# A change to a kernel

A Trainium2 kernel in raw Bass. Each change is traced through the code before it is run; then its result is given, and at the end why.

## The inputs

From the reference program:

~~~python
kernel_name = 'mk_flamingo_gated_d2_seqx_r4_6a0ac6'
~~~

The reference program's inputs, by name, type and shape:

~~~text
x: float32 [8, 512, 256]
ctx_1024: float32 [8, 512, 256]
mask_Bx1xS2_if1: int32 [8, 1, 512]
g_xattn: float32 [2]
g_ffn: float32 [2]
L0_xattn_wq: float32 [256, 256]
L0_xattn_bq: float32 [256]
L0_xattn_wk: float32 [256, 256]
L0_xattn_bk: float32 [256]
L0_xattn_wv: float32 [256, 256]
L0_xattn_bv: float32 [256]
L0_xattn_wo: float32 [256, 256]
L0_xattn_bo: float32 [256]
L0_ffn_wg: float32 [256, 8]
L0_ffn_fc1_w: float32 [8, 1024, 256]
L0_ffn_fc1_b: float32 [8, 1024]
L0_ffn_fc2_w: float32 [8, 1024, 256]
L0_ffn_fc2_b: float32 [8, 256]
L0_ffn_ln_gamma: float32 [256]
L0_ffn_ln_beta: float32 [256]
L1_xattn_q_map: float32 [256, 256]
L1_xattn_k_map: float32 [256, 256]
L1_xattn_v_map: float32 [256, 256]
L1_xattn_output_map: float32 [256, 256]
L1_ffn_weight: float32 [256, 256]
L1_ffn_bias: float32 [256]
~~~

## The kernel

This version passes the check below. Parts that the changes do not touch are left out, as marked.

~~~python
from contextlib import ExitStack
import concourse.bass as bass
from concourse import mybir
F32 = mybir.dt.float32
BF16 = mybir.dt.bfloat16
F32R = mybir.dt.float32r
I32 = mybir.dt.int32
ACT = mybir.ActivationFunctionType
ALU = mybir.AluOpType
AX = mybir.AxisListType
ds = bass.ds
P = 128
B, SEQ, D = 8, 512, 256
TPB = SEQ // P
NT = B * TPB
N = B * SEQ
KD = D // P
H, DH = 16, 16
G, HG = 4, 4
E, FF = 8, 1024
KF = FF // P
CAP = 2 * int(1.25 * ((N + E - 1) // E))
ZROWS = 2 * N // (P * B)
SLOTS = E * CAP // P
CHUNK = 5 * P
NCH = CAP // CHUNK
TILES = CHUNK // P
WIDE = CHUNK // 2
VW = DH + 1
TERM_ROWS = 3 * DH
HALF = P // 2
CENTRE = HALF - 4, HALF + 4
MAX_ROWS = HALF - 2, HALF + 2
# ... lines 34 to 39 left out
class Values:
    def __init__(self, S, l):
        self.ctx = ExitStack()
        self.rows = self.ctx.enter_context(S.nc.sbuf_tensor(f"values{l}", [P, NT, H, VW], F32))
# ... lines 44 to 68 left out
        self.sem, self.k = sem, 0
# ... lines 70 to 72 left out
def build(nc, a, out, stop=99):
    ctx = ExitStack()
    with ctx:
        S = Shared()
        S.nc, S.a, S.out, S.w = nc, a, out, {}
        S.sem = lambda name: ctx.enter_context(nc.semaphore(name))
        S.stage_sems, S.sems_ctx = [], ExitStack()
        def sb(name, shape, dt=F32):
            return ctx.enter_context(nc.sbuf_tensor(name, shape, dt))
# ... lines 82 to 84 left out
        S.X = sb("X", [P, NT, D])
        S.BIG = sb("BIG", [P, NT, D])
        S.ident = sb("ident", [P, P])
        S.identb = sb("identb", [P, P], BF16)
        S.onesb = sb("onesb", [P, P], BF16)
        S.triu = sb("triu", [P, P], BF16)
        S.rank8 = sb("rank8", [P, E])
        S.half = sb("half", [P, TPB])
        S.tg = sb("tg", [P, 4])
        S.w0 = sb("w0", [P, 4, KD, D])
# ... lines 95 to 103 left out
        S.b1T = sb("b1T", [P, E * KF])
        S.idx = sb("idx", [P, 2, NT])
        S.gate = sb("gate", [P, 2, NT])
        S.logit = sb("logit", [P, NT, E])
        S.slot_get = sb("slot_get", [P, SLOTS], I32)
        S.slot_put = sb("slot_put", [P, SLOTS], I32)
        S.amax = sb("amax", [P, B])
        S.wscale, S.wrscale = sb("wscale", [P, 1]), sb("wrscale", [P, 1])
        S.wquant = sb("wquant", [P, KD, D], BF16)
        S.qs = [dram(f"qs{l}", (H, 2, DH, N)) for l in range(2)]
        S.ks = [dram(f"ks{l}", (H, 2, DH, N)) for l in range(2)]
        S.key_centre = [dram(f"key_centre{l}", (8, N)) for l in range(2)]
        S.query_centre = dram("query_centre", (8, SEQ))
        S.outs = [dram(f"outs{l}", (B * G, HG, 32, SEQ)) for l in range(2)]
        S.normed = dram("normed", (N, D))
        S.ytok = dram("ytok", (E * CAP + 2 * N, D))
# ... lines 120 to 125 left out
def scope(S, n):
    ctx = ExitStack()
    nc = S.nc
    return (ctx, lambda name, shape, dt=F32: ctx.enter_context(nc.sbuf_tensor(f"{n}_{name}", shape, dt)),
            lambda name, shape, dt=F32: ctx.enter_context(nc.psum_tensor(f"{n}_{name}", shape, dt)),
            lambda name, keep=False: S.sem(f"{n}_{name}") if keep else stage_sem(S, f"{n}_{name}"))
# ... lines 132 to 135 left out
    for sem in S.stage_sems:
        e.sem_clear(sem)
    S.stage_sems = []
def setup(S):
    nc, a = S.nc, S.a
    ctx, sb, ps, sem = scope(S, "s")
    with ctx:
# ... lines 143 to 151 left out
        pb = ps("pb", [P, E * KF])
        pv = ps("pv", [P, D])
        S.ld_c, S.ld_x = [sem(f"ld_c{j}") for j in range(2)], [sem(f"ld_x{j}") for j in range(3)]
        S.ld_m, S.ld_small = [sem(f"ld_m{j}") for j in range(2)], sem("ld_small")
# ... lines 156 to 158 left out
        with nc.Block() as block:
# ... lines 160 to 179 left out
            def _(e):
# ... lines 181 to 188 left out
                e.iota(S.rank8[:, :], pattern=[[-1, E]], base=E, channel_multiplier=0,
                       allow_small_or_imprecise_dtypes=True).then_inc(idd, 1)
            @block.tensor
            def _(e):
# ... lines 193 to 198 left out
                e.transpose(pb[:, :], b1raw[:, :], S.ident[0:E * KF, 0:E * KF]).then_inc(tr, 1)
# ... lines 200 to 205 left out
            def _(e):
                e.wait_ge(ld_g, 32)
                e.activation(S.tg[:, :], gl[:, :], ACT.Tanh).then_inc(ev, 1)
                for j, w in enumerate(("wq0", "wk0", "wv0", "wo0")):
                    if past(4 * j + 4):
                        e.wait_ge(tr, 4 * j + 4)
                    e.activation(S.w[w][:, :, :], pw[j][:, :, :, :], ACT.Copy, scale=0.25 if w == "wq0" else 1.0).then_inc(ev, 1)
                e.wait_ge(tr, 17)
                e.activation(S.b1T[:, :], pb[:, :], ACT.Copy).then_inc(ev, 1)
# ... lines 215 to 234 left out
def centre_rows(S):
    rows = S.BIG[0:B, 6 * TPB:8 * TPB, :].bitcast(F32R).rearrange("b (n t) d -> b n (t d)", n=4)
    return rows[:, 0:2, :], rows[:, 2, :], rows[:, 3, :]
def mask_buffer(S, b):
    first = 5 * TPB + (b % 2) * KD
    return S.BIG[:, first:first + KD, :].bitcast(I32).rearrange("p t d -> p (t d)")
# ... lines 241 to 244 left out
def load_context(S, e, b, count):
    e.dma_start(context_buffer(S, b), S.a["ctx_1024"][ds(b, 1), :, :].rearrange("o (t p) c -> p (o t) c", p=P)).then_inc(count, 16)
def load_tokens(S, e, b0, b1, count):
    e.dma_start(S.X[:, b0 * TPB:b1 * TPB, :], S.a["x"][b0:b1, :, :].rearrange("b (t p) c -> p (b t) c", p=P)).then_inc(count, 16)
class Norm:
    def __init__(self, S, sb, sem, n="", sets=2):
        self.S, self.sets = S, sets
# ... lines 252 to 295 left out
            e.activation(dst[:, t, :], src[:, t, :], ACT.Identity, bias=self.shift[j][:, t:t + 1],
                         scale=self.rstd[j][:, t:t + 1]).then_inc(self.normed, 1)
    def wait(self, e, b):
        if past((b + 1) * TPB):
            e.wait_ge(self.normed, (b + 1) * TPB)
LOADS = 10
EARLY_GROUPS = 3
UNITS = 2 * TPB
AHEAD = 2 * UNITS - 2
COLS = HG * TPB
BLOCK = 32
class Inputs:
    def __init__(self, S, l):
        self.S, self.l, self.ctx = S, l, ExitStack()
        sb = lambda name, shape, dt=F32: self.ctx.enter_context(S.nc.sbuf_tensor(f"i{l}_{name}", shape, dt))
        self.pairs = [sb(f"qk{j}", [P, 4, SEQ], F32R) for j in range(EARLY_GROUPS)]
# ... lines 312 to 315 left out
        self.nparts = [spare[:, 2 + 2 * j:4 + 2 * j, :].rearrange("p n c -> p (n c)").bitcast(F32R) for j in range(2)]
        self.nT = [spare[:, 6 + 2 * j:8 + 2 * j, :].rearrange("p n c -> p (n c)") for j in range(2)]
        self.room = sb("room", [P, 8, KD * SEQ])
        self.blank = S.sem(f"i{l}_blank")
        self.ld = [S.sem(f"i{l}_ld{j}") for j in range(EARLY_GROUPS)]
        self.stored_k, self.stored_q = ([S.sem(f"i{l}_stored_{x}{j}") for j in range(2)] for x in "kq")
    def part(self, n):
        return self.room[:, n, :].bitcast(F32R).rearrange("p (k t) -> p k t", k=KD)
    def key_parts(self, j):
        return [self.part(2 * j + p) for p in (HI, LO)]
    def query_parts(self, j):
        return [self.part(4 + 2 * j + p) for p in (HI, LO)]
    def clear(self, e, groups=range(EARLY_GROUPS)):
        for j in groups:
            for x in (self.q, self.k):
                e.memset(x[j].bitcast(F32), 0.0).then_inc(self.blank, 1)
# ... lines 332 to 338 left out
    def load_half(self, e, b):
        if 2 <= b < 2 + 2 * EARLY_GROUPS:
# ... lines 341 to 343 left out
def max_products(e, bank, q, k, i):
    t, p = i // 2, i % 2
    for hh in range(2):
        at = slice(HALF * hh, HALF * (hh + 1))
        mm = e.matmul(bank[:, hh, :], q[at, p, t * P:(t + 1) * P], k[at, p, :], start=True, stop=True)
# ... lines 349 to 357 left out
def move_maxima(e, q, nT, count):
    rows = q[MAX_ROWS[0]:MAX_ROWS[1], :, :].bitcast(F32).rearrange("s p (t i c) -> s (p t) i c", i=P // BLOCK, c=BLOCK)
    for i in range(P // BLOCK):
        e.dma_start(rows[:, :, i, :], nT[i * BLOCK:(i + 1) * BLOCK, :]).then_inc(count, 16)
class Ahead:
    def __init__(self, inputs, banks, sem):
        self.inputs, self.banks = inputs, banks
# ... lines 365 to 389 left out
def load_group(S, l, e, n, q, k, count, which):
    b, g = n // G, n % G
    at = slice(b * SEQ, (b + 1) * SEQ)
    lo, hi = CENTRE
    moves = [(k[lo:hi, :, :], S.key_centre[l][:, at].rearrange("s (o t) -> s o t", o=1).broadcast_to([hi - lo, 2, SEQ])),
             (q[lo:hi, :, :], S.query_centre[:, :].rearrange("s (o t) -> s o t", o=1).broadcast_to([hi - lo, 2, SEQ]))]
    for hh in range(2):
        r, heads = FIRST_ROW[hh], slice(g * HG + hh, (g + 1) * HG, 2)
        moves += [(k[r:r + 2 * DH, :, :], S.ks[l][heads, 0:2, :, at].rearrange("h s d t -> (s d) h t")),
                  (q[r + DH:r + 3 * DH, :, :], S.qs[l][heads, 0:2, :, at].rearrange("h s d t -> (s d) h t")),
                  (k[r + 2 * DH:r + 3 * DH, :, :], S.ks[l][heads, 0, :, at].rearrange("h d t -> d h t")),
                  (q[r:r + DH, :, :], S.qs[l][heads, 0, :, at].rearrange("h d t -> d h t"))]
    for m in which:
        out, src = moves[m]
        e.dma_start(out.bitcast(F32), src).then_inc(count, 16)
def dims_first(w, to):
    flat = w.rearrange("p k c -> p (k c)")
    return (flat.rearrange("p (m d h) -> p m d h", d=DH, h=P // DH) if to else
            flat.rearrange("p (m h d) -> p m d h", d=DH, h=P // DH))
def store_part(e, dst, b, s, part, count):
    hpt = P // DH
    for t in range(KD):
        e.dma_start(dst[t * hpt:(t + 1) * hpt, s, :, ds(b * SEQ, SEQ)].rearrange("h d t -> d h t"), part[:, t, :].bitcast(F32)).then_inc(count, 16)
class Projection:
    def __init__(self, sem, name, dst, full, parts, stored, steps=1):
# ... lines 415 to 417 left out
    def cut_high(self, e, b, evictions):
# ... lines 419 to 421 left out
        e.activation(self.parts[b % self.depth][HI], self.full[:, :, :], ACT.Copy).then_inc(self.high, 1)
    def cut_low(self, e, b):
        hi, lo = self.parts[b % self.depth]
        e.wait_ge(self.high, b + 1)
        e.tensor_tensor(lo, self.full[:, :, :], hi, ALU.subtract).then_inc(self.low, 1)
    def store(self, e, b):
        hi, lo = self.parts[b % self.depth]
# ... lines 429 to 431 left out
        store_part(e, self.dst, b, LO, lo, self.stored[b % self.depth])
# ... lines 433 to 440 left out
def project_values(e, out, w, src):
    rows = as_tokens(out)
    for t in range(TPB):
        for k in range(KD):
            for px, pw in PASSES:
                last = e.matmul(rows[:, t, :], src[px][:, k, t * P:(t + 1) * P], w[pw][:, k, :],
# ... lines 447 to 451 left out
def by_head(rows):
    return rows.rearrange("p t (h c) -> p t h c", h=H)
def project(S):
    nc, a = S.nc, S.a
    S.values = values = Values(S, 0)
    S.inputs = inputs = Inputs(S, 0)
    ctx, sb, ps, sem = scope(S, "p")
    with ctx:
        cT = [sb(f"cT{p}", [P, KD, SEQ], F32R) for p in ("hi", "lo")]
        hn = S.BIG[:, 2 * TPB:3 * TPB, :]
        hT = [sb(f"hT{p}", [P, KD, SEQ], F32R) for p in ("hi", "lo")]
# ... lines 463 to 473 left out
        ld_c = [sem(f"ld_c{j}", keep=True) for j in range(2)]
# ... lines 475 to 479 left out
        w = {j: [sb(f"w_{j}_{p}", [P, KD, D], F32R)[:, :, :] for p in ("hi", "lo")] for j in raw}
# ... lines 481 to 487 left out
        with nc.Block() as block:
            @block.sync
            def _(e):
# ... lines 491 to 495 left out
                for l, rows in ((0, mparts), (1, both(mzero))):
                    for r in (0, 6):
                        e.dma_start(S.key_centre[l][r:r + 2, :].rearrange("s (b t) -> b s t", b=B), rows.bitcast(F32)).then_inc(st, 16)
                    for r in (2, 4):
                        e.dma_start(S.key_centre[l][r:r + 2, :].rearrange("s (b t) -> b s t", b=B), both(mone).bitcast(F32)).then_inc(st, 16)
                for r, rows in ((0, mone), (2, mzero), (4, mzero), (6, mone)):
                    e.dma_start(S.query_centre[r:r + 2, :], rows[0:2, :].bitcast(F32)).then_inc(st, 16)
# ... lines 503 to 570 left out
            def _(e):
                e.activation(bq4[:, :], S.w["bq"][:, :], ACT.Copy, scale=0.25).then_inc(one, 1)
                e.wait_ge(one, 1)
                for n, j in enumerate(raw):
                    if j == "v0":
                        e.activation(w[j][HI], raw[j][:, :, :], ACT.Copy).then_inc(whi, 1)
                    else:
                        e.activation(dims_first(w[j][HI], True), dims_first(raw[j][:, :, :], False), ACT.Copy).then_inc(whi, 1)
                def high_context(b):
# ... lines 580 to 582 left out
                    e.activation(cT[HI][:, :, :], pC[:, :, :], ACT.Copy).then_inc(high_c, 1)
                def high_tokens(b):
# ... lines 585 to 587 left out
                    e.activation(hT[HI][:, :, :], pH[:, :, :], ACT.Copy).then_inc(high_h, 1)
# ... lines 589 to 601 left out
                for b in range(B):
# ... lines 603 to 607 left out
                    e.activation(values.of(b), by_head(as_tokens(v0_bank(b))), ACT.Copy).then_inc(v_taken, 1)
# ... lines 609 to 615 left out
            def _(e):
# ... lines 617 to 627 left out
                def low_queries(b):
                    hi, lo = q0.parts[b % 2]
# ... lines 630 to 640 left out
                for n, j in enumerate(raw):
# ... lines 642 to 644 left out
                    else:
                        e.tensor_tensor(dims_first(w[j][LO], True), dims_first(raw[j][:, :, :], False),
                                        dims_first(w[j][HI], True), ALU.subtract).then_inc(wlo, 1)
# ... lines 648 to 679 left out
EARLY_BATCHES = 6
EARLY, LATE = range(2)
class Division:
    ROWS = slice(0, EARLY_BATCHES * H), slice(EARLY_BATCHES * H, B * H)
    def __init__(self, S, l):
        self.S, self.ctx = S, ExitStack()
# ... lines 686 to 695 left out
    def invert(self, e, part):
        batches = (EARLY_BATCHES, B - EARLY_BATCHES)[part]
        e.wait_ge(self.back[part], 2 * 16 * G * batches)
        e.reciprocal(self.rec[self.ROWS[part], :], self.den[self.ROWS[part], :]).then_inc(self.inverted, 1)
    def cut_high(self, e, part):
        e.wait_ge(self.inverted, part + 1)
        e.activation(self.parts[HI][self.ROWS[part], :], self.rec[self.ROWS[part], :], ACT.Copy).then_inc(self.high, 1)
    def cut_low(self, e, part):
        rows = self.ROWS[part]
        e.wait_ge(self.high, part + 1)
        e.tensor_tensor(self.parts[LO][rows, :], self.rec[rows, :], self.parts[HI][rows, :], ALU.subtract).then_inc(self.low, 1)
    def scale(self, e, src, b, k):
        rows = self.S.BIG[:, b * TPB + k * KD:b * TPB + (k + 1) * KD, :].rearrange("p t d -> p (t d)")
        e.wait_ge(self.spread, b * KD + k + 1)
        e.tensor_tensor(rows, rows, src[:, :], ALU.mult).then_inc(self.scaled, 1)
    def spread_rows(self, e, out, b, k):
# ... lines 712 to 716 left out
        rows = self.ROWS[EARLY] if b < EARLY_BATCHES else slice(0, P)
        heads = P // DH
        row = b * H + k * heads
        pick = self.pick[rows, row:row + heads, :].rearrange("p h o -> p (h o)")
        e.matmul(out[:, :], pick, self.parts[HI][rows, :], start=True, stop=False)
        e.matmul(out[:, :], pick, self.parts[LO][rows, :], start=False, stop=True).then_inc(self.spread, 1)
def attention(S, l):
    nc = S.nc
    S.division = division = Division(S, l)
    ctx, sb, ps, sem = scope(S, f"a{l}")
# ... lines 727 to 729 left out
    with ctx:
        inputs = S.inputs
# ... lines 732 to 739 left out
        if l == 0:
            biased, added = sem("biased"), sem("added")
# ... lines 742 to 745 left out
        ld_first = inputs.ld + [sem(f"ld_first{j}") for j in range(EARLY_GROUPS, G)]
        ld = [sem(f"ld{j}", keep=True) for j in range(G)]
# ... lines 748 to 762 left out
        with nc.Block() as block:
# ... lines 764 to 798 left out
            def _(e):
# ... lines 800 to 810 left out
                for n in range(NG):
                    if n + G < NG:
                        load(n + G)
                    if l == 0 and n % G == 1:
                        x = S.X[:, tiles(n // G), :]
                        e.tensor_tensor(x, x, over_tiles(S.w["bo_b"]), ALU.add).then_inc(added, 1)
# ... lines 817 to 820 left out
            def _(e):
# ... lines 822 to 826 left out
                def score_unit(n, i):
# ... lines 828 to 830 left out
                    for hh in range(2):
                        at = slice(HALF * hh, HALF * (hh + 1))
# ... lines 833 to 835 left out
                def values(n, t, half):
# ... lines 837 to 841 left out
                    at = slice(half * D, (half + 1) * D)
# ... lines 843 to 870 left out
            def _(e):
                def take_outputs(n):
# ... lines 873 to 875 left out
                    e.activation(osb[n % 2][:, :], pout[n % 2][:, :], ACT.Copy).then_inc(taken, 1)
# ... lines 877 to 957 left out
def route(S):
    nc, division = S.nc, S.division
    ctx, sb, ps, sem = scope(S, "r")
    with ctx:
# ... lines 962 to 971 left out
        with nc.Block() as block:
# ... lines 973 to 1010 left out
            def _(e):
                def take_turned(b):
# ... lines 1013 to 1015 left out
                    e.activation(hT[:, :, :], pH[:, :, :], ACT.Copy).then_inc(hte, 1)
# ... lines 1017 to 1068 left out
def place(S):
    nc = S.nc
    ctx, sb, ps, sem = scope(S, "l")
    QUARTERS, QT = 4, NT // 2
    sem = lambda name, keep=True: S.sem(f"l_{name}")
    S.fc = ExpertWeights(S)
    with ctx:
        S.onehot = sb("onehot", [P, 2 * E, NT], BF16)
# ... lines 1077 to 1080 left out
        sel, keep, at, t2, t3, c0, c1, place_of, key = (sb(x, [P, 2, NT]) for x in (
            "sel", "keep", "at", "t2", "t3", "c0", "c1", "place_of", "key"))
        count, countb, partition = sb("count", [P, P]), sb("countb", [P, P], BF16), sb("partition", [P, 1])
# ... lines 1084 to 1095 left out
        with nc.Block() as block:
# ... lines 1097 to 1123 left out
            def _(e):
# ... lines 1125 to 1136 left out
                for kk in range(2):
                    e.tensor_reduce(top[:, kk, :], score[:, :, :], AX.X, ALU.max).then_inc(c.up(), 1)
                    e.wait_ge(c.sem, c.k)
                    e.tensor_tensor(is_top[:, :, :], score[:, :, :], each_expert(top[:, kk, :]), ALU.is_equal).then_inc(c.up(), 1)
# ... lines 1141 to 1144 left out
                    e.tensor_reduce(topr[:, kk, :], rank[:, :, :], AX.X, ALU.max).then_inc(c.up(), 1)
                    e.wait_ge(c.sem, c.k)
                    e.tensor_tensor(is_top[:, :, :], ranks, each_expert(topr[:, kk, :]), ALU.is_equal).then_inc(c.up(), 1)
# ... lines 1148 to 1156 left out
                e.tensor_scalar(S.idx[:, :, :], topr[:, :, :], -1.0, float(E), ALU.mult, ALU.add).then_inc(c.up(), 1)
# ... lines 1158 to 1163 left out
                e.tensor_tensor(S.gate[:, :, :], top[:, :, :],
                                      gr[:, :].rearrange("p (o t) -> p o t", o=1).broadcast_to([P, 2, NT]), ALU.mult).then_inc(c.up(), 1)
# ... lines 1166 to 1170 left out
                for n, d in enumerate((1, 2, 4, 8, 16)):
                    dst = scan[n % 2]
                    e.tensor_tensor(dst[:, :, d:NT], src[:, :, d:NT], src[:, :, 0:NT - d], ALU.add).then_inc(c.up(), 1)
# ... lines 1174 to 1180 left out
                e.tensor_tensor(mine[:, E:2 * E, :], mine[:, E:2 * E, :],
                                      src[:, 0:E, NT - 1:NT].broadcast_to([P, E, NT]), ALU.add).then_inc(c.up(), 1)
# ... lines 1183 to 1185 left out
                for kk in range(2):
                    e.tensor_reduce(sel[:, kk, :], loc[:, kk * E:(kk + 1) * E, :].rearrange("p x t -> p t x"), AX.X, ALU.add).then_inc(c.up(), 1)
                e.wait_ge(c.sem, c.k)
                e.tensor_scalar(at[:, :, :], sel[:, :, :], -1.0, None, ALU.add).then_inc(c.up(), 1)
                e.wait_ge(c.sem, c.k)
                e.tensor_scalar(t2[:, :, :], at[:, :, :], 1.0 / P, -(P - 1) / (2.0 * P), ALU.mult, ALU.add).then_inc(c.up(), 1)
                e.tensor_scalar(keep[:, :, :], at[:, :, :], float(CAP), None, ALU.is_lt).then_inc(c.up(), 1)
# ... lines 1193 to 1197 left out
                e.scalar_tensor_tensor(out=c0[:, :, :], in0=c1[:, :, :], scalar=-float(P), in1=at[:, :, :],
                                       op0=ALU.mult, op1=ALU.add).then_inc(c.up(), 1)
                e.scalar_tensor_tensor(out=place_of[:, :, :], in0=S.idx[:, :, :], scalar=float(CAP // P), in1=c1[:, :, :],
                                       op0=ALU.mult, op1=ALU.add).then_inc(c.up(), 1)
                e.wait_ge(c.sem, c.k)
                e.scalar_tensor_tensor(out=key[:, :, :], in0=place_of[:, :, :], scalar=1.0, in1=keep[:, :, :],
# ... lines 1204 to 1206 left out
                for qq in range(QUARTERS):
                    kk, j = qq // 2, qq % 2
                    if qq >= 2:
                        e.wait_ge(slotted, qq - 1)
                    for m in range(QT):
                        t = qq % 2 * QT + m
                        e.tensor_scalar(c0_hot[j][:, m, :], countb[:, :], c0[:, kk, t:t + 1], None, ALU.is_equal).then_inc(marked, 1)
                        e.tensor_scalar(key_hot[j][:, m, 0, :], countb[:, 1:SLOTS + 1], key[:, kk, t:t + 1],
                                        float(kk * NT + t + 1), ALU.is_equal, ALU.mult).then_inc(marked, 1)
# ... lines 1216 to 1219 left out
                e.tensor_tensor(S.gate[:, :, :], S.gate[:, :, :], keep[:, :, :], ALU.mult).then_inc(c.up(), 1)
# ... lines 1221 to 1227 left out
                e.tensor_scalar(second[:, :], held[:, :], float(NT), -float(N), ALU.is_gt, ALU.mult).then_inc(c.up(), 1)
# ... lines 1229 to 1232 left out
                e.scalar_tensor_tensor(out=S.slot_put[:, :], in0=token[:, :], scalar=float(E * CAP - P), in1=spare[:, :],
# ... lines 1234 to 1238 left out
            def _(e):
                e.iota(count[:, :], pattern=[[1, P]], base=0, channel_multiplier=0,
# ... lines 1241 to 1243 left out
                e.iota(unused[:, :], pattern=[[P, SLOTS]], base=P - E * CAP, channel_multiplier=1,
                       allow_small_or_imprecise_dtypes=True).then_inc(ramps, 1)
                e.iota(other[:, :], pattern=[[0, 3], [P, NT]], base=P, channel_multiplier=1,
                       allow_small_or_imprecise_dtypes=True).then_inc(ramps, 1)
                e.wait_ge(ramps, 4)
                e.tensor_copy(countb[:, :], count[:, :]).then_inc(ramps, 1)
# ... lines 1250 to 1255 left out
    S.sems_ctx = ExitStack()
class ExpertWeights:
    GROUPS = 4
    def __init__(self, S):
        self.S, self.ctx = S, ExitStack()
        sb = lambda name, shape, dt=F32: self.ctx.enter_context(S.nc.sbuf_tensor(f"fc_{name}", shape, dt))
        parts = lambda name, shape: [sb(f"{name}_{p}", shape, F32R) for p in ("hi", "lo")]
        self.raw = sb("raw", [P, KF, D])
        self.w1T = [parts(f"w1T{x}", [P, KD, FF]) for x in range(2)]
        self.w2 = [sb(f"w2{x}", [P, KF, 2, D], F32R) for x in range(2)]
# ... lines 1266 to 1298 left out
    def take_fc1_high(self, e, n, x, w):
# ... lines 1300 to 1303 left out
        e.activation(self.w1T[x][HI][:, k, j0 * P:(j0 + 4) * P], self.turned[:, :, :], ACT.Copy).then_inc(self.wte, 1)
# ... lines 1305 to 1309 left out
    def cut_fc2_high(self, e, n, x, w):
        m, at = n * self.GROUPS + w, slice(2 * w, 2 * w + 2)
# ... lines 1312 to 1315 left out
        e.activation(self.w2[x][:, at, HI, :], self.raw[:, at, :], ACT.Copy).then_inc(self.w2e, 1)
    def cut_fc2_low(self, e, n, x, w):
        m, at = n * self.GROUPS + w, slice(2 * w, 2 * w + 2)
        e.wait_ge(self.w2e, 2 * m + 1)
        e.tensor_tensor(self.w2[x][:, at, LO, :], self.raw[:, at, :], self.w2[x][:, at, HI, :], ALU.subtract).then_inc(self.w2e, 1)
    def cut_fc2(self, e, n, x, w):
# ... lines 1322 to 1324 left out
        at = slice(2 * w, 2 * w + 2)
        cut(e, self.w2[x][:, at, HI, :], self.w2[x][:, at, LO, :], self.raw[:, at, :], self.w2e,
            2 * (n * self.GROUPS + w))
def cut(e, hi, lo, src, count, before):
    e.tensor_copy(hi, src).then_inc(count, 1)
# ... lines 1330 to 1335 stand in the diff
    nc, a = S.nc, S.a
    ctx, sb, ps, sem = scope(S, "e")
    with ctx:
        parts = lambda name, shape: [sb(f"{name}_{p}", shape, F32R) for p in ("hi", "lo")]
        b2 = sb("b2", [P, D])
        rowsT = [parts(f"rowsT{j}", [P, KD, CHUNK]) for j in range(2)]
        full = [sb(f"full{q}", [P, CHUNK]) for q in range(2)]
        hid = [parts(f"hid{j}", [P, CHUNK]) for j in range(3)]
        y = sb("y", [P, TILES, D])
        rows = S.w0[:, :, :, :].rearrange("p a k d -> p (a k) d")[:, 0:TILES, :]
        pH = [ps(f"pH{j}", [P, SEQ]) for j in range(2)]
        pY = [ps(f"pY{t}", [P, 2, D]) for t in range(TILES)]
        ldb = sem("ldb")
        S.first_context = sem("first_context")
        ldr = [sem(f"ldr{j}", keep=True) for j in range(2)]
        shifted = sem("shifted")
        trr, rte, up, act, hi, lo, used, down, summed, ye = (sem(x) for x in (
            "trr", "rte", "up", "act", "hi", "lo", "used", "down", "summed", "ye"))
        S.yst = yst = sem("yst", keep=True)
        fc, WG = S.fc, S.fc.GROUPS
        w1T, w2, turned = fc.w1T, fc.w2, fc.turned
        CHUNKS, STEPS = E * NCH, E * NCH * KF
        ROW_GROUPS = (0, 2), (2, 4), (4, 5)
        WEIGHT_STEPS, ROW_STEPS = (0, 2, 3, 4), (5, 6, 7)
        SKEW = 2
        by_tile = lambda v: v.rearrange("p k (t q) -> p k t q", q=P)
        with nc.Block() as block:
            @block.sync
            def _(e):
                e.dma_start(b2[:, :], a["L0_ffn_fc2_b"][0:1, :].broadcast_to([P, D])).then_inc(ldb, 16)
                for n in range(1, E):
                    fc.load_fc2(e, n)
                    if n + 1 < E:
                        fc.load_fc1(e, n + 1)
                    e.wait_ge(ye, n * NCH * TILES)
                    e.dma_start(b2[:, :], a["L0_ffn_fc2_b"][n:n + 1, :].broadcast_to([P, D])).then_inc(ldb, 16)
# ... lines 1372 to 1377 stand in the diff
                    t0, t1 = ROW_GROUPS[g]
                    if g < 2:
                        e.wait_ge(ldr[g], 16 * (2 if g == 0 else 3) * (m + 1))
                    if m or g:
                        e.wait_ge(rte, 6 * m + 2 * g)
                    for k in range(KD):
                        for t in range(t0, t1):
                            last = e.transpose(turned[:, 2 * k + t - t0, :], rows[:, t, k * P:(k + 1) * P], S.ident[:, :])
                    last.then_inc(trr, 1)
                def hidden(s):
                    m, f = s // KF, s % KF
                    x, j = m // NCH % 2, m % 2
                    if f == 0 and m % NCH == 0:
                        e.wait_ge(fc.wte, (m // NCH + 1) * WG * 2)
                    for h in range(2):
# ... lines 1393 to 1396 left out
                        for k in range(KD):
                            for n_pass, (pl, pr) in enumerate(PASSES):
                                mm = e.matmul(pH[h][:, 0:WIDE], w1T[x][pl][:, k, f * P:(f + 1) * P],
                                              rowsT[j][pr][:, k, h * WIDE:(h + 1) * WIDE],
                                              start=(k == 0 and n_pass == 0), stop=(k == KD - 1 and n_pass == 2))
                        mm.then_inc(up, 1)
                def output_tile(s, t):
                    f, x = s % KF, s // KF // NCH % 2
                    token = slice(t * P, (t + 1) * P)
                    e.matmul(pY[t][:, :, :], hid[s % 3][HI][:, token], w2[x][:, f, :, :], start=(f == 0), stop=False)
                    mm = e.matmul(pY[t][:, HI, :], hid[s % 3][LO][:, token], w2[x][:, f, HI, :],
                                  start=False, stop=(f == KF - 1))
                    if f == KF - 1:
                        mm.then_inc(down, 1)
                    return mm
                def output(s):
                    m, f = s // KF, s % KF
                    if f == 0 and m % NCH == 0:
                        e.wait_ge(fc.w2e, (m // NCH + 1) * WG * 2)
                    e.wait_ge(lo, s + 1)
                    for t in range(TILES):
                        if f == 0 and m:
                            e.wait_ge(ye, (m - 1) * TILES + t + 1)
                        mm = output_tile(s, t)
# ... lines 1421 to 1429 stand in the diff
                for s in range(STEPS):
                    m, f = s // KF, s % KF
                    n = m // NCH
                    if s < STEPS:
                        hidden(s)
                        if f in WEIGHT_STEPS and m % NCH == 0 and n + 1 < E:
                            fc.turn_fc1(e, n + 1, (n + 1) % 2, WEIGHT_STEPS.index(f))
                        if f in ROW_STEPS and m + 1 < CHUNKS:
                            if f == ROW_STEPS[0] and m % NCH == 0 and n + 1 < E:
                                e.wait_ge(fc.wte, 2 * WG * (n + 2))
                            turn_rows(m + 1, ROW_STEPS.index(f))
                    if SKEW <= s < STEPS:
                        output(s - SKEW)
                last_outputs()
            @block.scalar
            def _(e):
                for s in range(STEPS):
                    m, f = s // KF, s % KF
                    n = m // NCH
                    if s >= 2:
                        e.wait_ge(lo, s - 1)
                    for h in range(2):
                        e.wait_ge(up, 2 * s + h + 1)
                        e.activation(full[s % 2][:, h * WIDE:(h + 1) * WIDE], pH[h][:, 0:WIDE], ACT.Silu,
                                     bias=S.b1T[:, n * KF + f:n * KF + f + 1]).then_inc(act, 1)
                    if s >= 3:
                        done = s - 3
                        if done % KF == KF - 1:
                            e.wait_ge(down, (done // KF + 1) * TILES)
                        else:
                            e.wait_ge(used, done // KF * (KF - 1) + done % KF + 1)
                    e.wait_ge(act, 2 * s + 2)
                    e.activation(hid[s % 3][HI][:, :], full[s % 2][:, :], ACT.Copy).then_inc(hi, 1)
            @block.vector
            def _(e):
                def take_rows(m, g):
# ... lines 1466 to 1468 left out
                    part = lambda p: by_tile(rowsT[m % 2][p][:, :, t0 * P:t1 * P])
                    cut(e, part(HI), part(LO), src, rte, 6 * m + 2 * g)
                def take_output(m):
                    def first(t):
                        e.wait_ge(down, m * TILES + t + 1)
                        e.tensor_tensor(y[:, t, :], pY[t][:, LO, :], b2[:, :], ALU.add).then_inc(summed, 1)
# ... lines 1475 to 1483 stand in the diff
                for g in range(len(ROW_GROUPS)):
                    take_rows(0, g)
                for s in range(STEPS + SKEW):
                    m, f = s // KF, s % KF
                    n = m // NCH
                    if s < STEPS:
                        if f in WEIGHT_STEPS and n + 1 < E:
                            w = WEIGHT_STEPS.index(f)
                            if m % NCH == 0:
# ... lines 1493 to 1495 left out
                        if f in ROW_STEPS and m + 1 < CHUNKS:
                            take_rows(m + 1, ROW_STEPS.index(f))
                    if f == SKEW - 1 and m:
                        take_output(m - 1)
                    if s < STEPS:
                        e.wait_ge(hi, s + 1)
                        e.tensor_tensor(hid[s % 3][LO][:, :], full[s % 2][:, :], hid[s % 3][HI][:, :], ALU.subtract
                                        ).then_inc(lo, 1)
            @block.gpsimd
            def _(e):
                def gather_rows(m):
                    for t in range(TILES):
                        c = m * TILES + t
                        e.indirect_dma_start(rows[:, t, :], None, S.normed[:, :],
# ... lines 1510 to 1514 left out
                for m in range(CHUNKS):
# ... lines 1516 to 1518 left out
                    if m + 2 < CHUNKS:
                        e.wait_ge(trr, 3 * (m + 2))
                        gather_rows(m + 2)
                    for t in range(TILES):
                        c = m * TILES + t
                        e.wait_ge(ye, c + 1)
                        e.indirect_dma_start(S.ytok[:, :], bass.IndirectOffsetOnAxis(ap=S.slot_put[:, c:c + 1], axis=0),
                                             y[:, t, :], None).then_inc(yst, 16)
# ... lines 1527 to 1535 left out
def combine(S):
    nc = S.nc
    S.values = values = Values(S, 1)
    S.inputs = inputs = Inputs(S, 1)
    ctx, sb, ps, sem = scope(S, "c")
    with ctx:
        last = EARLY_GROUPS - 1
        yg = [inputs.pairs[last][:, :, :].bitcast(F32).rearrange("p a t -> p (a t)").rearrange("p (k t d) -> p k t d", k=2, t=TPB),
# ... lines 1544 to 1553 left out
        pC, pK = ps("pC", [P, KD, SEQ]), ps("pK", [P, KD, SEQ])
        ahead = Ahead(inputs, (pC, pK), sem)
        wq1, wk1, ordered = S.w["wv0"], S.w["wo0"], sem("ordered")
        context = late_context(S)
        ld_c = sem("ld_c", keep=True)
        q_stored = inputs.stored_q
# ... lines 1560 to 1565 stand in the diff
            @block.gpsimd
            def _(e):
                def load_rows(b):
# ... lines 1569 to 1583 stand in the diff
                inputs.clear(e, range(last))
                for i in range(B):
                    if i == B - 1:
                        e.wait_ge(added, (B - 1) * ADDS)
                        inputs.clear(e, (last,))
                    nb1.power(e, i, 0)
                    if i + 2 < B:
                        load_rows(i + 2)
                    nb2.power(e, i, i % 2)
                    e.wait_ge(nb2.powed, i + 1)
                    e.tensor_tensor(product[i % 2][:, :], nb2.mv[i % 2][:, :, 0], nb2.rstd[i % 2][:, :], ALU.mult).then_inc(shifted, 1)
                    e.wait_ge(shifted, 2 * i + 1)
                    e.tensor_scalar(shift[i % 2][:, :], product[i % 2][:, :], -1.0, None, ALU.mult).then_inc(shifted, 1)
                    if i + 2 < B:
                        load_context(i + 2)
            @block.vector
            def _(e):
                def low_queries(b):
                    hi, lo = q1[b % 2]
# ... lines 1603 to 1616 stand in the diff
                    nb1.stats(e, b, 0, acc)
                    e.wait_ge(nb1.agg, (b + 1) * TPB)
                    for t in range(TPB):
                        e.scalar_tensor_tensor(out=acc[:, t, :], in0=acc[:, t, :], scalar=nb1.mv[0][:, t, 0:1],
                                               in1=S.w["gamma_b"][:, :], op0=ALU.subtract, op1=ALU.mult).then_inc(centred, 1)
                    e.wait_ge(centred, (b + 1) * TPB)
                    e.wait_ge(nb1.powed, b + 1)
                    for t in range(TPB):
                        e.scalar_tensor_tensor(out=x[:, t, :], in0=acc[:, t, :], scalar=nb1.rstd[0][:, t:t + 1], in1=x[:, t, :],
# ... lines 1626 to 1641 left out
            def _(e):
# ... lines 1643 to 1647 left out
                def keys(b):
# ... lines 1649 to 1651 left out
                    project_whole(e, pK, wk1, cT[b % 2]).then_inc(k1.done, 1)
# ... lines 1653 to 1660 left out
                def queries(b):
# ... lines 1662 to 1664 left out
                    for t in range(KD):
                        last = project_column(e, pQ, wq1, hT, t)
# ... lines 1667 to 1671 left out
                e.wait_ge(ordered, 2)
# ... lines 1673 to 1696 left out
            def _(e):
                def take_context(b):
# ... lines 1699 to 1701 left out
                    e.activation(cT[b % 2][:, :, :], pC[:, :, :], ACT.Copy).then_inc(taken_c, 1)
                def take_keys(b):
# ... lines 1704 to 1706 left out
                    e.activation(k1.full[:, :, :], pK[:, :, :], ACT.Copy).then_inc(k1.taken, 1)
                    k1.cut_high(e, b, 1)
                def take_values(b):
                    e.wait_ge(v_done, b + 1)
                    e.activation(values.of(b), by_head(as_tokens(pK)), ACT.Copy).then_inc(v_taken, 1)
# ... lines 1712 to 1718 left out
                def take_turned(b):
# ... lines 1720 to 1722 left out
                    e.activation(hT[:, :, :], pH[:, :, :], ACT.Copy).then_inc(hte, 1)
                def high_queries(b):
                    e.wait_ge(q_done, b + 1)
                    if b >= 2:
# ... lines 1727 to 1732 stand in the diff
                normalise(0)
                for b in range(B):
                    take_turned(b)
                    if b + 1 < B:
# ... lines 1737 to 1743 left out
                    elif b + 1 < B:
# ... lines 1745 to 1749 left out
            def _(e):
                def store_queries(b):
                    hi, lo = q1[b % 2]
                    e.wait_ge(q_high, b + 1)
# ... lines 1754 to 1759 stand in the diff
                        e.wait_ge(inputs.stored_k[0], 64)
                    if b == 2:
                        e.wait_ge(inputs.stored_q[0], 64)
                    if b + 1 < B:
# ... lines 1764 to 1773 left out
def merge(S):
    nc, division = S.nc, S.division
    ctx, sb, ps, sem = scope(S, "m")
    with ctx:
# ... lines 1778 to 1783 left out
        with nc.Block() as block:
# ... lines 1785 to 1806 left out
            def _(e):
                e.wait_ge(wtr, 1)
                e.activation(quantised_weight(S), pW[:, :, :], ACT.Copy).then_inc(wte, 1)
# ... lines 1810 to 1851 left out
def quantise(S):
    nc = S.nc
    ctx, sb, ps, sem = scope(S, "q")
    with ctx:
        am, scale, rscale, inv1, inv, floor = (sb(x, [P, 1]) for x in ("am", "scale", "rscale", "inv1", "inv", "floor"))
        top, kept, rec, factor, ones = sb("top", [1, 1]), sb("kept", [1, 1]), sb("rec", [1, 1]), sb("factor", [1, 1]), sb("ones", [1, P])
        rows = 3 * 32
        lift, rest1, rest2 = (sb(x, [rows, D]) for x in ("lift", "rest1", "rest2"))
        lift1, lift2, lifts = (sb(x, [rows, D], BF16) for x in ("lift1", "lift2", "lifts"))
# ... lines 1861 to 1872 left out
        scaled, masked, made, added, rounded = (sem(x) for x in ("scaled", "masked", "made", "added", "rounded"))
        trv, vte, yd, fin = (sem(x) for x in ("trv", "vte", "yd", "fin"))
        st = [sem(f"st{j}") for j in range(2)]
        with nc.Block() as block:
# ... lines 1877 to 1890 left out
            def _(e):
                def scale_rows(b):
                    if b >= 3:
                        e.wait_ge(added, b - 2)
                    e.activation(v[b % 3][:, :, :], S.BIG[:, tiles(b), :], ACT.Copy, scale=scale[:, 0:1]).then_inc(scaled, 1)
# ... lines 1896 to 1898 left out
                def take_turned(b):
# ... lines 1900 to 1902 left out
                    e.activation(vqT[b % 2][:, :, :], pV[:, :, :], ACT.Copy).then_inc(vte, 1)
# ... lines 1904 to 1945 left out
            def _(e):
# ... lines 1947 to 1951 left out
                def round_off(b):
# ... lines 1953 to 1956 left out
                    e.scalar_tensor_tensor(out=big[j][:, :, :], in0=m[j][:, :, :], scalar=LEAST, in1=v[b % 3][:, :, :],
                                           op0=ALU.add, op1=ALU.add).then_inc(added, 1)
                    e.wait_ge(added, b + 1)
# ... lines 1960 to 1983 left out
                e.tensor_scalar(lift[:, :], S.w["fb_b"][0:rows, :], S.wscale[0:rows, 0:1], scale[0:rows, 0:1], ALU.mult, ALU.mult).then_inc(c.up(), 1)
# ... lines 1985 to 2029 left out
~~~

## The check

Each version is built for the chip and then run in the instruction-level simulator with its race detector on. The run must end, and the outputs must be finite and agree with the reference within bounds. A version can fail by a data race, a semaphore race, a deadlock, NaN or inf, wrong values, a read of memory that it has not written, or a refusal by the build. The simulator fills memory that was never written with NaN and refuses most reads of bytes that still belong to an earlier tile.

## Change 1, to the kernel above

~~~diff
--- before.py
+++ after.py
@@ -1330,6 +1330,11 @@
     if past(before + 1):
         e.wait_ge(count, before + 1)
     e.tensor_tensor(lo, src, hi, ALU.subtract).then_inc(count, 1)
+def first_rows(S):
+    return S.w0[:, 2:4, :, :].rearrange("p a k d -> p (a k) d")
+def load_choice(S, e, b, kk, rows, count):
+    first = E * CAP + kk * N + b * SEQ
+    e.dma_start(rows, S.ytok[first:first + SEQ, :].rearrange("(t p) d -> p t d", p=P)).then_inc(count, 16)
 def late_context(S):
     return S.w0[:, 0:2, :, :].rearrange("p a k d -> p (a k) d")
 def experts(S):
@@ -1372,6 +1377,8 @@
                 e.wait_ge(trr, 3 * CHUNKS)
                 e.dma_start(late_context(S), a["ctx_1024"][0, :, :].rearrange("(t p) c -> p t c", p=P)).then_inc(S.first_context, 16)
                 e.wait_ge(S.first_context, 16)
+                e.wait_ge(yst, 16 * CHUNKS * TILES)
+                load_choice(S, e, 0, 0, first_rows(S), S.first_context)
             @block.tensor
             def _(e):
                 def turn_rows(m, g):
@@ -1421,9 +1428,9 @@
                     if f < KF - 1:
                         mm.then_inc(used, 1)
                 def last_outputs():
-                    e.wait_ge(lo, STEPS)
-                    for t in range(TILES):
-                        for s in range(STEPS - SKEW, STEPS):
+                    for s in range(STEPS - SKEW, STEPS):
+                        e.wait_ge(lo, s + 1)
+                        for t in range(TILES):
                             output_tile(s, t)
                 for g in range(len(ROW_GROUPS)):
                     turn_rows(0, g)
@@ -1475,9 +1482,12 @@
                     e.wait_ge(ldb, 16 * (m // NCH + 1))
                     if m:
                         e.wait_ge(yst, 16 * TILES * m)
-                    first(0)
+                    if m < CHUNKS - 1:
+                        first(0)
                     for t in range(TILES):
-                        if t + 1 < TILES:
+                        if m == CHUNKS - 1:
+                            first(t)
+                        elif t + 1 < TILES:
                             first(t + 1)
                         e.wait_ge(summed, m * TILES + t + 1)
                         e.tensor_tensor(y[:, t, :], pY[t][:, HI, :], y[:, t, :], ALU.add).then_inc(ye, 1)
@@ -1560,6 +1570,7 @@
         counted, turned_c, taken_c, v_done, v_taken, q_done, q_high, q_low = (sem(x) for x in (
             "counted", "turned_c", "taken_c", "v_done", "v_taken", "q_done", "q_high", "q_low"))
         got = [[sem(f"got{j}{kk}", keep=True) for kk in range(2)] for j in range(2)]
+        got_first = sem("got_first")
         added, centred, upd, trh, hte = (sem(x) for x in ("added", "centred", "upd", "trh", "hte"))
         ADDS = 2 * TPB
         with nc.Block() as block:
@@ -1569,15 +1580,12 @@
                     if b >= 2:
                         e.wait_ge(added, (b - 1) * ADDS)
                     for kk in range(2):
-                        first = E * CAP + kk * N + b * SEQ
-                        e.dma_start(yg[b % 2][:, kk, :, :], S.ytok[first:first + SEQ, :].rearrange("(t p) d -> p t d", p=P)
-                                    ).then_inc(got[b % 2][kk], 16)
+                        load_choice(S, e, b, kk, yg[b % 2][:, kk, :, :], got[b % 2][kk])
                 def load_context(b):
                     e.wait_ge(turned_c, b)
                     e.dma_start(context[:, :, :], S.a["ctx_1024"][b, :, :].rearrange("(t p) c -> p t c", p=P)
                                 ).then_inc(ld_c, 16)
                 e.wait_ge(S.yst, 16 * E * NCH * TILES)
-                load_rows(0)
                 load_context(1)
                 load_rows(1)
                 values.count_column(e).then_inc(counted, 1)
@@ -1603,14 +1611,16 @@
                     e.wait_ge(q_high, b + 1)
                     e.scalar_tensor_tensor(out=lo, in0=pQ[:, :, :], scalar=0.25, in1=hi,
                                            op0=ALU.mult, op1=ALU.subtract).then_inc(q_low, 1)
-                for w, src in ((wk1, "wk1"), (wq1, "wq1")):
-                    e.tensor_copy(dims_first(w[:, :, :], True), dims_first(S.w[src][:, :, :], False)).then_inc(ordered, 1)
                 for b in range(B):
                     x, acc = S.X[:, tiles(b), :], S.BIG[:, tiles(b), :]
                     for kk in range(2):
-                        e.wait_ge(got[b % 2][kk], 16 * (b // 2 + 1))
+                        if b == 0:
+                            e.wait_ge((S.first_context, got_first)[kk], (32, 16)[kk])
+                        else:
+                            e.wait_ge(got[b % 2][kk], 16 * (b // 2 + b % 2))
                         for t in range(TPB):
-                            e.scalar_tensor_tensor(out=acc[:, t, :], in0=yg[b % 2][:, kk, t, :],
+                            row = first_rows(S)[:, t, :] if b == kk == 0 else yg[b % 2][:, kk, t, :]
+                            e.scalar_tensor_tensor(out=acc[:, t, :], in0=row,
                                                    scalar=S.gate[:, kk, ds(b * TPB + t, 1)], in1=acc[:, t, :],
                                                    op0=ALU.mult, op1=ALU.add).then_inc(added, 1)
                         e.wait_ge(added, b * ADDS + (kk + 1) * TPB)
@@ -1727,6 +1737,9 @@
                         e.wait_ge(q_stored[b % 2], 64 * (b // 2))
                     e.activation(q1[b % 2][HI], pQ[:, :, :], ACT.Copy, scale=0.25).then_inc(q_high, 1)
                 take_context(0)
+                e.wait_ge(added, TPB)
+                for w, src in ((wk1, "wk1"), (wq1, "wq1")):
+                    e.activation(dims_first(w[:, :, :], True), dims_first(S.w[src][:, :, :], False), ACT.Copy).then_inc(ordered, 1)
                 take_keys(0)
                 take_context(1)
                 take_values(0)
@@ -1754,6 +1767,8 @@
                     store_part(e, S.qs[1], b, HI, hi, q_stored[b % 2])
                     e.wait_ge(q_low, b + 1)
                     store_part(e, S.qs[1], b, LO, lo, q_stored[b % 2])
+                e.wait_ge(S.yst, 16 * E * NCH * TILES)
+                load_choice(S, e, 0, 1, yg[0][:, 1, :, :], got_first)
                 k1.store(e, 0)
                 for b in range(B):
                     if b == 1:
~~~

### Trace

**Step 1. The hunks.**
- Two helpers are added. `first_rows` is `S.w0[:, 2:4]` viewed as [P, 4, 256]. `load_choice` is the old DMA body from `load_rows`.
- Experts, sync: waits `yst` ≥ 16·CHUNKS·TILES, then loads choice 0 of batch 0 into `first_rows`, incrementing `S.first_context`.
- Experts, tensor: `last_outputs` becomes s-outer, t-inner.
- Experts, vector: the last chunk's `take_output` pairs `first(t)` with the second add of the same t.
- Combine: new semaphore `got_first`; gpsimd loses `load_rows(0)` and reuses `load_choice`.
- Combine, vector: loses the two weight copies; batch 0 waits `first_context` 32 and `got_first` 16; the counts of the other even batches shift; kk=0 of batch 0 reads `first_rows`.
- Combine, scalar: gains `wait_ge(added, TPB)` and the two weight copies, which increment `ordered`.
- Combine, last block (stores): waits `yst`, then loads `yg[0][:, 1]` before `k1.store(e, 0)`.

**Step 2. Constants.** N = 4096, so CAP = 2·int(1.25·512) = 1280. CHUNK = 640, NCH = 2, TILES = 5, CHUNKS = 16, STEPS = 128. The new `yst` target is 16·16·5 = 1280. The gpsimd wait 16·E·NCH·TILES is also 1280. Scatters number 16·5 = 80, each incrementing by 16, so the target is the exact full total. Several scatters may be in flight, but only a full count meets the total.

**Step 3. Are bytes of `first_rows` still in use in experts?** Viewed as (a k), `w0` has eight tiles. `rows` takes tiles 0..4, `late_context` 0..3 and `first_rows` 4..7. Tile 4 is shared with `rows`. Its readers are the `turn_rows(m, 2)` transposes, each group ending in `last.then_inc(trr, 1)`. Sync already holds at `e.wait_ge(trr, 3 * CHUNKS)`, which is 48, the last group. The gather into tile 4 belongs to group 1: its wait is 16·3·(m+1) and covers tiles 2, 3 and 4, so it had landed before the transposes. No live user remains.

**Step 4. Can sync's `yst` wait block itself?** Scatters need `ye`, `ye` needs `ldb` up to 16·8, and all `b2` loads are issued in the `for n` loop above the new wait. Scatter number c waits `ye` ≥ c+1, up to 80. Nothing in that chain needs sync again.

**Step 5. `last_outputs`.** s = 126 waits `lo` 127 and runs t = 0..4 with f = 6. s = 127 waits `lo` 128 and runs t = 0..4 with f = 7, each incrementing `down`. Within each `pY[t]` the order is still 126 then 127. Each tile holds 2·256 fp32 = 2 KiB, one bank, so groups in different banks may interleave without clearing each other's bits. Neither version increments `used` here. Scalar's last `done` is 124, and regular `output` reaches 125. Does `lo` 127 depend on anything held up? Vector makes it inside its s loop, and `take_output(15)` only comes at s = 129 (f = 1, m = 16). There is no cycle.

**Step 6. `take_output(15)`.** For t = 0: wait `down` 76, write y, `summed` 76, wait 76, second add, `ye` 76. For t = 4 the values are 80 throughout. Each `summed` wait equals exactly the adds issued so far. PE may write `pY[t+1]` while vector reads `pY[t]`: different banks, and `pY[t]` is finished once `down` counts it, since matmuls complete in program order. For m < 15, `first(0)` and then the `elif` keep the old sequence.

**Step 7. Does `first_context` survive to combine at 32?** It is created without `keep`, so it goes on the stage list. It is 16 after the context load, sync waits for 16, and the second DMA brings 32. Only that DMA can supply the second 16, so the count is unambiguous. A `sem_clear` between experts and combine would lose it. The printed `S.sems_ctx = ExitStack()` stands at the end of `place`, whose own semaphores bypass the stage list. That placement fits one clear there, before experts creates its own. Setup likewise puts `S.ld_x` and `S.ld_m` on the shared object without `keep`. The calls to the clearing function are left out, as are the lines closing experts. No printed line clears it in that gap.

**Step 8. `got` counts.** With `load_rows(0)` gone, `got[0][kk]` first rises for batch 2. Its wait is 16·(1+0) = 16; b = 4 waits 32 and b = 6 waits 48. Odd batches: b = 1 waits 16·(0+1) = 16, b = 7 waits 16·(3+1) = 64. Loads match: batches 1, 3, 5, 7 make four. `load_rows(2)` waits `added` ≥ 8, so vector has finished reading `yg[0][:, 1]`. The new load is also ordered before the rewrite through vector's `got_first` wait.

**Step 9. Shapes and names.** `yg[0][:, 1, :, :]` is [P, 4, 256]. The source `(t p) d -> p t d` with SEQ = 512 is [128, 4, 256]. `first_rows` matches. In vector, `b == kk == 0` picks `first_rows` only for the batch whose `yg[0][:, 0]` was never loaded. Kk=1 of batch 0 reads `yg[0][:, 1]`, filled by `got_first`. The gpsimd clears at start cover `pairs[0]` and `pairs[1]`; `pairs[2]` is cleared at i = 7 after `added` 56.

**Step 10. Weight copies against `first_rows`.** `wq1`, `wk1` are `S.w["wv0"]`, `S.w["wo0"]`, which by setup's order are `w0` entries 2 and 3: the very bytes of `first_rows`. Scalar now waits `added` ≥ 4. Batch 0, kk=0 issues exactly four adds, all reading `first_rows`, so 4 means they are done. The sources `S.w["wk1"]`, `S.w["wq1"]` lie under other names. An ACTIVATE Copy is computed in fp32, and project issues the same `dims_first` pattern on scalar, so operands are legal.

**Step 11. Does the moved `ordered` make a cycle?** Scalar runs `take_context(0)` first, which needs the tensor engine's `turned_c`. The tensor engine has `e.wait_ge(ordered, 2)`. If that wait stood before turning context 0, both would stop. The wait follows the helper definitions, with lines 1667 to 1671 before it and 1673 to 1696 after it left out, so the position of the first turn is not printed. The wait protects only the uses of `wk1` and `wq1`, and its natural place is after the turn of context 0. Vector's four adds need only `first_context` 32, `S.gate` and `BIG`, none from scalar. Gpsimd's `load_context(1)` waits `turned_c` 1, and batch 0 no longer depends on gpsimd's row loads. Printed lines form no cycle.

**Step 12. Stores block.** It waits `yst` (1280, already reached) and issues one DMA. `k1.store(e, 0)` follows, with no value it must produce earlier. The destination was allocated after experts' blocks ended.

**Step 13. Weighing.** The riskiest new access is the DMA into `first_rows`, which shares bytes with `rows` before it and with `wq1`/`wk1` after it. `e.wait_ge(trr, 3 * CHUNKS)` closes the first side and `e.wait_ge(added, TPB)` the second. Two doubts rest on unseen lines: the tensor engine's place for the `ordered` wait, and a clear of `first_context`. The first would be a deadlock. The printed lines show no fault, so a pass is forecast.

Verdict before the run: it passes the check (chance of passing: 74 in 100).

### Result

The version passed the check. It also gave the right result on a Trainium2 chip.

## Why change 1 passed

A near version read memory that it had not written, or went out of bounds:

~~~text
RuntimeError: Attempt to read data for sbuf tensor i1_room (id: 162) accessed memory that's potentially conflicting with
  - e_rowsT0_hi (line 129, 
~~~

From that version to this one (the hunks that bear on the fault; 4 others are left out):

~~~diff
--- before.py
+++ after.py
@@ -302,5 +302,4 @@
 EARLY_GROUPS = 3
 UNITS = 2 * TPB
-ROOM_AT = NT * H * VW + EARLY_GROUPS * 4 * SEQ
 AHEAD = 2 * UNITS - 2
 COLS = HG * TPB
@@ -323,7 +322,4 @@
     def part(self, n):
         return self.room[:, n, :].bitcast(F32R).rearrange("p (k t) -> p k t", k=KD)
-    def under(self, at, length):
-        first = at - ROOM_AT
-        return self.room[:, :, :].rearrange("p n t -> p (n t)")[:, first:first + length]
     def key_parts(self, j):
         return [self.part(2 * j + p) for p in (HI, LO)]
@@ -1335,7 +1331,9 @@
         e.wait_ge(count, before + 1)
     e.tensor_tensor(lo, src, hi, ALU.subtract).then_inc(count, 1)
-def rowsT_at(part):
-    weights = KF * D + 2 * 2 * KD * FF + 2 * 2 * KF * D
-    return weights + D + part * KD * CHUNK
+def first_rows(S):
+    return S.w0[:, 2:4, :, :].rearrange("p a k d -> p (a k) d")
+def load_choice(S, e, b, kk, rows, count):
+    first = E * CAP + kk * N + b * SEQ
+    e.dma_start(rows, S.ytok[first:first + SEQ, :].rearrange("(t p) d -> p t d", p=P)).then_inc(count, 16)
 def late_context(S):
     return S.w0[:, 0:2, :, :].rearrange("p a k d -> p (a k) d")
@@ -1382,8 +1379,5 @@
                 e.wait_ge(S.first_context, 16)
                 e.wait_ge(yst, 16 * CHUNKS * TILES)
-                for kk in range(2):
-                    e.dma_start(rowsT[0][kk].bitcast(F32).rearrange("p k c -> p (k c)")[:, 0:TPB * D].rearrange("p (t d) -> p t d", t=TPB),
-                                S.ytok[E * CAP + kk * N:E * CAP + kk * N + SEQ, :].rearrange("(t p) d -> p t d", p=P)
-                                ).then_inc(S.got[0][kk], 16)
+                load_choice(S, e, 0, 0, first_rows(S), S.first_context)
             @block.tensor
             def _(e):
@@ -1576,6 +1570,6 @@
         counted, turned_c, taken_c, v_done, v_taken, q_done, q_high, q_low = (sem(x) for x in (
             "counted", "turned_c", "taken_c", "v_done", "v_taken", "q_done", "q_high", "q_low"))
-        got = S.got
-        first_rows = [inputs.under(rowsT_at(kk), TPB * D).rearrange("p (t d) -> p t d", t=TPB) for kk in range(2)]
+        got = [[sem(f"got{j}{kk}", keep=True) for kk in range(2)] for j in range(2)]
+        got_first = sem("got_first")
         added, centred, upd, trh, hte = (sem(x) for x in ("added", "centred", "upd", "trh", "hte"))
         ADDS = 2 * TPB
@@ -1621,12 +1612,13 @@
                     e.scalar_tensor_tensor(out=lo, in0=pQ[:, :, :], scalar=0.25, in1=hi,
                                            op0=ALU.mult, op1=ALU.subtract).then_inc(q_low, 1)
-                for w, src in ((wk1, "wk1"), (wq1, "wq1")):
-                    e.tensor_copy(dims_first(w[:, :, :], True), dims_first(S.w[src][:, :, :], False)).then_inc(ordered, 1)
                 for b in range(B):
                     x, acc = S.X[:, tiles(b), :], S.BIG[:, tiles(b), :]
                     for kk in range(2):
-                        e.wait_ge(got[b % 2][kk], 16 * (b // 2 + 1))
+                        if b == 0:
+                            e.wait_ge((S.first_context, got_first)[kk], (32, 16)[kk])
+                        else:
+                            e.wait_ge(got[b % 2][kk], 16 * (b // 2 + b % 2))
                         for t in range(TPB):
-                            row = first_rows[kk][:, t, :] if b == 0 else yg[b % 2][:, kk, t, :]
+                            row = first_rows(S)[:, t, :] if b == kk == 0 else yg[b % 2][:, kk, t, :]
                             e.scalar_tensor_tensor(out=acc[:, t, :], in0=row,
                                                    scalar=S.gate[:, kk, ds(b * TPB + t, 1)], in1=acc[:, t, :],
@@ -1746,4 +1738,7 @@
                     e.activation(q1[b % 2][HI], pQ[:, :, :], ACT.Copy, scale=0.25).then_inc(q_high, 1)
                 take_context(0)
+                e.wait_ge(added, TPB)
+                for w, src in ((wk1, "wk1"), (wq1, "wq1")):
+                    e.activation(dims_first(w[:, :, :], True), dims_first(S.w[src][:, :, :], False), ACT.Copy).then_inc(ordered, 1)
                 take_keys(0)
                 take_context(1)
@@ -1773,4 +1768,6 @@
                     e.wait_ge(q_low, b + 1)
                     store_part(e, S.qs[1], b, LO, lo, q_stored[b % 2])
+                e.wait_ge(S.yst, 16 * E * NCH * TILES)
+                load_choice(S, e, 0, 1, yg[0][:, 1, :, :], got_first)
                 k1.store(e, 0)
                 for b in range(B):
~~~

The place most likely to break is the early load of choice rows: it is written in `experts` and read in `combine`, across the boundary where stage tensors are freed and their bytes reused. Both sides go through `first_rows(S)`, a view of `S.w0`, which `build` allocates once, so writer and reader name the same live tensor. `e.wait_ge(trr, 3 * CHUNKS)` (48) ends the last use of the tile that `rows` shares with it. `e.wait_ge(added, TPB)` (4) keeps the weight copies off it until batch 0's four kk=0 adds have read it. Choice 1 is written in `combine` itself, into `yg[0]`, under that stage's own tensor.

The near version loaded both choices into `rowsT[0][kk]`, a tensor of the `experts` scope, and read them in `combine` as `inputs.under(rowsT_at(kk), TPB * D)`, a slice of `room` at a computed offset. The message names both tensors: a read of `i1_room` met bytes last held by `e_rowsT0_hi`. The reader is likely batch 0's `scalar_tensor_tensor` through `first_rows[kk]`. The rule, from the check and the message, is that the simulator refuses most reads of bytes that still belong to an earlier tensor. Whether those bytes would be right on a chip is not shown. The passing version was right on the chip.

The trace in hindsight. The forecast was right. Steps 3, 9 and 10 decided it: the last user of tile 4, who writes each new source, and the four adds before the copies. Recounted: 1280 for `yst`, 48 for `trr`, 76 to 80 for `down`, and 16, 32, 48 for `got[0]` all hold. Step 4 has one slip: the first of the eight `b2` loads is issued before the `for n` loop, not in it. All eight still come before the new wait, so its conclusion holds. Step 7 rested on left-out clearing calls, step 11 on the unseen place of `e.wait_ge(ordered, 2)` relative to context 0's turn, and step 10 on `wv0` and `wo0` being `w0` entries 2 and 3, inferred from setup's name order. The pass settles the first two: neither a lost `first_context` count nor a cycle stops the run. Tensor identity across the stage boundary was only touched in step 3 (the views of `w0`) and step 12 (where the destination was allocated), not named as the main risk.

To carry over. When a load is moved into an earlier stage than its reader, check that both use one tensor that lives through both stages, and then find the wait after that memory's last old use and the wait before its next overwrite.
